# A change to a kernel

A Trainium2 kernel in Tile for eight cores. Each change is traced through the code before it is run; then its result is given, and at the end why.

## The inputs

From the reference program:

~~~python
kernel_name = 'mk_xattn_ffn_d1_seqx_r8_085450'
~~~

The reference program's inputs, by name, type and shape, before any split over the cores:

~~~text
x: bfloat16 [4, 256, 256]
ctx_1024: bfloat16 [4, 256, 128]
L0_xattn_in_proj_w: bfloat16 [256, 128]
L0_xattn_conv_w: bfloat16 [256, 1, 4]
L0_xattn_conv_b: bfloat16 [256]
L0_xattn_x_proj_w: bfloat16 [40, 256]
L0_xattn_dt_proj_w: bfloat16 [256, 8]
L0_xattn_dt_proj_b: bfloat16 [256]
L0_xattn_A_log: bfloat16 [256, 16]
L0_xattn_D: bfloat16 [256]
L0_ffn_router_w: bfloat16 [64, 256]
L0_ffn_w_gate: bfloat16 [64, 128, 256]
L0_ffn_w_up: bfloat16 [64, 128, 256]
L0_ffn_w_down: bfloat16 [64, 256, 128]
~~~

## The kernel

This version passes the check below.

~~~python
import ml_dtypes
import numpy as np
import concourse.bass as bass
from concourse import mybir
from concourse.masks import make_identity
from concourse.libnrt import PhysicalAddress, get_dma_mask_from_physical, logical_to_physical_core_id
ACT = mybir.ActivationFunctionType
OP = mybir.AluOpType
BF = mybir.dt.bfloat16
F32 = mybir.dt.float32
I32 = mybir.dt.int32
ENG = mybir.EngineType
CAP = 32
PIECES = (((0, 128),), ((0, 48), (48, 48), (96, 32)))
def input_shard_spec():
    ab = ("core_a", "core_b")
    return {
        "x": (ab, None, None),
        "ctx_1024": (ab, None, None),
        "L0_xattn_dt_proj_w": ("hbm", None),
        "L0_xattn_dt_proj_b": ("hbm",),
        "L0_xattn_A_log": ("hbm", None),
        "L0_xattn_D": ("hbm",),
    }
def route(arm, rank):
    dst = logical_to_physical_core_id(arm.logical - arm.logical % 8 + rank)
    return PhysicalAddress.from_phys(dst), get_dma_mask_from_physical(int(arm) % 128, dst)
def kernel(tc, ins, outs):
    nc = tc.nc
    V, S, G, T = nc.vector, nc.scalar, nc.gpsimd, nc.tensor
    out = outs[0]
    pid = nc.vector.partition_id()
    half = pid % 2
    other = 1 - half
    bf = lambda a: np.ascontiguousarray(a, dtype=np.float32).astype(ml_dtypes.bfloat16)
    eye = np.eye(128, dtype=np.float32)
    c_exp = nc.inline_tensor(bf(np.repeat(eye, 16, axis=1)), name="c_exp")
    pp = np.arange(128)
    cc_ = np.zeros((128, 137), np.float32)
    cc_[:, 136] = pp % 32 + 1
    cc_[:, 0:128] = pp[:, None] < pp[None, :]
    cc_[:, 128:136] = (pp[:, None] // 16) == np.arange(8)[None, :]
    c_cst = nc.inline_tensor(bf(cc_), name="c_cst")
    c_iot = nc.inline_tensor(bf(np.tile(np.repeat(np.arange(CAP) + 1.0, 8)[None, :], (128, 1))), name="c_iot")
    with tc.manual_schedule(
        engines={ENG.Activation, ENG.DVE, ENG.PE, ENG.Pool}
    ), tc.sbuf_pool(name="cst", bufs=1) as P, tc.sbuf_pool(name="wrk", bufs=2) as W, tc.psum_pool(
        name="ps", bufs=2
    ) as PS:
        def sb(shape, dt, name):
            return P.tile(shape, dt, name=name)
        def bank(tag, dt=F32, bufs=None):
            return PS.tile([128, 512 if dt == F32 else 1024], dt, name=tag, tag=tag, bufs=bufs)
        cst = sb([128, 137], BF, "cst")
        iot_ = sb([128, 256], BF, "iot")
        ctx = sb([128, 2, 128], BF, "ctx")
        inw = sb([128, 2, 128], BF, "inw")
        xp2 = sb([128, 2, 256], BF, "xp2")
        xr = sb([128, 256], BF, "xr")
        cw = sb([128, 2, 4], BF, "cw")
        cbias = sb([128, 2], BF, "cbias")
        xp = sb([40, 256], BF, "xp")
        dtw = sb([128, 8], BF, "dtw")
        dtb = sb([128, 1], BF, "dtb")
        alog = sb([128, 16], BF, "alog")
        dsk = sb([128, 1], BF, "dsk")
        E = sb([128, 2048], BF, "E")
        rw = sb([64, 256], BF, "rw")
        wgn = sb([128, 8, 256], BF, "wgn")
        wun = sb([128, 8, 256], BF, "wun")
        wdn = sb([128, 2, 8, 128], BF, "wdn")
        slot = sb([128, 1], F32, "slot")
        idb = sb([128, 128], BF, "idb")
        idf = sb([128, 128], F32, "idf")
        ldg = nc.gpsimd.dma_start
        ld = nc.sync.dma_start
        ldg = nc.gpsimd.dma_start
        ldg(out=ctx[:], in_=ins["ctx_1024"][0].rearrange("(c p) d -> p c d", p=128))
        make_identity(nc, idb[:])
        idn = idb[:]
        ones = sb([128, 1], BF, "ones")
        G.memset(ones[:], 1.0)
        tri = cst[:, 0:128]
        s8 = cst[:, 128:136]
        iot = iot_[:].rearrange("p (s e) -> p s e", e=8)
        zero = sb([128, 512], BF, "zero")
        V.memset(zero[:], 0.0)
        def warm(n, cols=512):
            dum = PS.tile([128, 512], F32, name="dum", tag="D", bufs=1)
            for _ in range(n):
                T.matmul(dum[:, 0:cols], zero[:, 0:128], zero[:, 0:cols], start=True, stop=True)
        scr = sb([128, 16], BF, "scr")
        V.memset(scr[:, bass.ds(half, 1)], 0.0)
        V.memset(scr[:, bass.ds(other, 1)], 0.0)
        warm(4)
        hT = sb([128, 259], BF, "hT")
        G.memset(hT[:, 0:3], 0.0)
        ldg(out=cbias[:], in_=ins["L0_xattn_conv_b"].rearrange("(c p) -> p c", p=128), allow_slow_non_contiguous=True)
        ldg(out=dtb[:], in_=ins["L0_xattn_dt_proj_b"].rearrange("(p o) -> p o", o=1))
        ldg(out=dsk[:], in_=ins["L0_xattn_D"].rearrange("(p o) -> p o", o=1))
        ld(out=cw[:], in_=ins["L0_xattn_conv_w"].rearrange("(c p) o k -> p c (o k)", p=128))
        ld(out=inw[:], in_=ins["L0_xattn_in_proj_w"].rearrange("(c p) d -> p c d", p=128))
        ld(out=alog[:], in_=ins["L0_xattn_A_log"][:, :])
        ld(out=dtw[:], in_=ins["L0_xattn_dt_proj_w"][:, :])
        ld(out=xp[:], in_=ins["L0_xattn_x_proj_w"][:, :])
        ld(out=rw[:], in_=ins["L0_ffn_router_w"][:, :])
        ld(out=xp2[:], in_=ins["x"][0].rearrange("(s p) d -> p s d", s=2))
        ld(out=E[:], in_=c_exp[:])
        ld(out=cst[:], in_=c_cst[:])
        ld(out=iot_[:], in_=c_iot[:])
        own = bass.ds(nc.sync.partition_id() * 8, 8)
        ld(out=wgn[:], in_=ins["L0_ffn_w_gate"][own].rearrange("e i h -> i e h"))
        ld(out=wun[:], in_=ins["L0_ffn_w_up"][own].rearrange("e i h -> i e h"))
        for c in range(2):
            ld(out=wdn[:, c], in_=ins["L0_ffn_w_down"][own, c * 128 : c * 128 + 128, :].rearrange("e p i -> p e i"))
        yg = [sb([128, 128], BF, f"yg{c}") for c in range(2)]
        yr = sb([128, 128], BF, "yr")
        xnb = sb([128, 256], BF, "xnb")
        xna = sb([128, 8, 256], BF, "xna")
        pk = sb([128, 192], BF, "pk")
        pkr = sb([128, 192], BF, "pkr")
        G.memset(pk[:, 128:192], 0.0)
        by_kind = lambda t: t[:, 0:128].rearrange("p (s k e) -> p k s e", k=2, e=8)
        pcs = [by_kind(pk)[:, c] for c in range(2)]
        pcr = sb([128, 8, 8], BF, "pcr")
        pkT = sb([128, 128], BF, "pkT")
        ptr = nc.dram_tensor("ptr", [16, 8, 128], BF)
        rept = sb([128, 2, 2, 8, 128], BF, "rept")
        part, rp = ([[sb([128, 8, w], BF, f"{nm}{th}{o}") for o, w in PIECES[th]] for th in range(2)] for nm in ("part", "rp"))
        fin = [[sb([128, w], BF, f"fin{th}{o}") for o, w in PIECES[th]] for th in range(2)]
        fina = [sb([128, 8, 128], BF, f"fina{th}") for th in range(2)]
        eps = sb([128, 1], F32, "eps")
        G.memset(eps[:], 1e-5)
        make_identity(nc, idf[:])
        NDA = 5
        dA = [sb([128, 2, 256], F32, f"dA{k}") for k in range(NDA)]
        for k in range(NDA):
            G.memset(dA[k][:, :, 0:1], 0.0)
        for th in range(2):
            G.memset(fina[th][:], 0.0)
        with tc.collective(
            replica_groups=[list(range(8))],
            shared_outs=[yr[:], xna[:], pcr[:], ptr[:], *[t[:] for t in rp[0] + rp[1]], pkr[:], *[t[:] for t in fina]],
            sems=14,
        ) as cc:
            s_y, s_x0, s_x1, s_p, s_c, s_s, *s_rf = cc.sems
            s_r, s_f = ((v[:1], v[1:]) for v in (s_rf[:4], s_rf[4:]))
            def send(dst, src_of, sem, rank_of):
                for arm in tc.SwitchCoreId([ENG.Pool], n=128):
                    r = arm.logical % 8
                    to = rank_of(r)
                    if to is not None:
                        pa, mask = route(arm, to)
                        cc.remote_dma(dst(r), src_of(r), remote_sem=sem, pid=pa.pnc, routing_id=pa.rid, dma_engine_mask=mask)
            dgD = sb([128, 128], BF, "dgD")
            S.preload_act_table_set("natural_log_exp_and_others")
            aneg = sb([128, 16], BF, "aneg")
            aexp = sb([128, 16], F32, "aexp")
            S.activation(aexp[:], alog[:], ACT.Exp)
            S.activation(aneg[:], aexp[:], ACT.Copy, scale=-1.0)
            S.preload_act_table_set("silu_and_others")
            dg = [sb([128, 4, 128], BF, f"dg{c}") for c in range(2)]
            for c in range(2):
                for k in range(4):
                    V.tensor_scalar(out=dg[c][:, k], in0=idn, scalar1=cw[:, c, k : k + 1], scalar2=None, op0=OP.mult)
            wk = sb([128, 2, 4, 128], BF, "wk")
            px = [bank("B"), bank("B")]
            pw = [bank("A"), bank("A")]
            ph = bank("T", BF)
            pt = bank("T", BF)
            dwT = sb([8, 128], BF, "dwT")
            warm(5, 128)
            T.matmul(pw[0][:], inw[:, 0], dg[0][:].rearrange("p k e -> p (k e)"), start=True, stop=True)
            for c in range(2):
                T.transpose(ph[:, c * 128 : c * 128 + 128], ctx[:, c], idn)
            T.matmul(pw[1][:], inw[:, 1], dg[1][:].rearrange("p k e -> p (k e)"), start=True, stop=True)
            T.transpose(pt[0:8, 128:256], dtw[:], idn)
            for k in range(0, 4, 2):
                V.tensor_copy(out=wk[:, 0, k : k + 2].rearrange("p k e -> p (k e)"), in_=pw[0][:, k * 128 : k * 128 + 256])
                if k == 0:
                    V.tensor_copy(out=hT[:, 3:259], in_=ph[:, 0:256])
            S.activation(wk[:, 1].rearrange("p k e -> p (k e)"), pw[1][:], ACT.Copy)
            V.tensor_copy(out=dwT[:], in_=pt[0:8, 128:256])
            EA = sb([128, 2048], BF, "EA")
            def ea(eng, lo, hi):
                eng.tensor_tensor(
                    out=EA[:, lo * 16 : hi * 16].rearrange("p (d n) -> p d n", n=16),
                    in0=E[:, lo * 16 : hi * 16].rearrange("p (d n) -> p d n", n=16),
                    in1=aneg[:].unsqueeze(1).to_broadcast([128, hi - lo, 16]),
                    op=OP.mult,
                )
            ea(G, 32, 128)
            for c in range(2):
                for k in range(4):
                    T.matmul(px[c][:, 0:256], wk[:, c, k], hT[:, k : k + 256], start=k == 0, stop=k == 3)
            pm = bank("A")
            for c in range(2):
                T.matmul(pm[:, c * 128 : c * 128 + 128], xp[0:8, c * 128 : c * 128 + 128], dwT[:], start=True, stop=True)
            for j in range(2):
                T.transpose(pt[:, j * 40 : j * 40 + 40], xp[:, j * 128 : j * 128 + 128], idn[0:40, 0:40])
            rst = sb([64, 6], F32, "rst")
            rmv = sb([64, 2], F32, "rmv")
            V.bn_stats(out=rst[:], in_=rw[:])
            V.bn_aggr(out=rmv[:], in_=rst[:])
            rwc = sb([64, 256], F32, "rwc")
            for c, h in enumerate((half, other)):
                V.tensor_scalar(
                    out=rwc[:, c * 128 : c * 128 + 128], in0=rw[:, bass.ds(h * 128, 128)], scalar1=rmv[:, 0:1], scalar2=None,
                    op0=OP.subtract,
                )
            zst = sb([128, 6], F32, "zst")
            mvz = sb([128, 2], F32, "zmv")
            rsz = sb([128, 1], F32, "rsz")
            V.bn_stats(out=zst[:], in_=xp2[:, bass.ds(half, 1), :].rearrange("p s d -> p (s d)"))
            mT = sb([128, 2, 128], BF, "mT")
            V.tensor_copy(out=mT[:].rearrange("p c d -> p (c d)"), in_=pm[:, 0:256])
            lB = sb([128, 2, 2, 8, 16], BF, "lB")
            for j in range(2):
                V.tensor_copy(
                    out=lB[:, j],
                    in_=pt[:, 0:80].rearrange("p (c m) -> p c m", c=2)[:, :, 8 + 16 * j : 24 + 16 * j].unsqueeze(2).to_broadcast([128, 2, 8, 16]),
                )
            V.tensor_copy(out=xr[:], in_=xp2[:, bass.ds(half, 1), :].rearrange("p s d -> p (s d)"))
            u = sb([128, 2, 256], BF, "u")
            for c in range(2):
                S.activation(u[:, c], px[c][:, 0:256], ACT.Silu, bias=cbias[:, c : c + 1])
            S.preload_act_table_set("natural_log_exp_and_others")
            pd = bank("A")
            for c in range(2):
                T.matmul(pd[:, 0:256], mT[:, c], u[:, c], start=c == 0, stop=c == 1)
            pbc = bank("B")
            for j in range(2):
                for c in range(2):
                    T.matmul(
                        pbc[:, j * 256 : j * 256 + 256], lB[:, j, c].rearrange("p r n -> p (r n)"), u[:, c],
                        start=c == 0, stop=c == 1,
                    )
            warm(2, 256)
            sa = sb([128, 256], F32, "sa")
            dt = sb([128, 256], BF, "dt")
            dtu = sb([128, 256], BF, "dtu")
            BC = sb([128, 2, 256], BF, "BC")
            uo = sb([128, 256], BF, "uo")
            ts = slice(0, 128), slice(128, 256)
            for t in ts:
                V.tensor_scalar(out=sa[:, t], in0=pd[:, t], scalar1=dtb[:], scalar2=30.0, op0=OP.add, op1=OP.min)
            for t in ts:
                S.activation(sa[:, t], sa[:, t], ACT.Exp)
            V.tensor_copy(out=BC[:, 0], in_=pbc[:, 0:256])
            V.tensor_copy(out=uo[:], in_=u[:, bass.ds(half, 1), :].rearrange("p a l -> p (a l)"))
            for t in ts:
                S.activation(sa[:, t], sa[:, t], ACT.Ln, bias=1.0)
            ea(V, 0, 32)
            for t in ts:
                V.scalar_tensor_tensor(out=dt[:, t], in0=pd[:, t], scalar=dtb[:], in1=sa[:, t], op0=OP.add, op1=OP.max)
            for t in ts:
                V.tensor_tensor(out=dtu[:, t], in0=dt[:, t], in1=uo[:, t], op=OP.mult)
            S.activation(BC[:, 1], pbc[:, 256:512], ACT.Copy)
            dskf = sb([128, 1], F32, "dskf")
            S.activation(dskf[:], dsk[:], ACT.Copy)
            S.activation(dgD[:], idn, ACT.Copy, scale=dskf[:])
            V.bn_aggr(out=mvz[:], in_=zst[:])
            szT = sb([128, 256], BF, "szT")
            wgT = sb([128, 2, 8, 128], BF, "wgT")
            wuT = sb([128, 2, 8, 128], BF, "wuT")
            wdT = sb([128, 8, 256], BF, "wdT")
            def tr_gu(src, dst, kc, es, eng=None):
                p = bank("T", BF)
                n = len(es)
                for k, e in enumerate(es):
                    T.transpose(p[:, k * 128 : k * 128 + 128], src[:, e, kc * 128 : kc * 128 + 128], idn)
                to = dst[:, kc, es[0] : es[0] + n].rearrange("p e i -> p (e i)"), p[:, 0 : n * 128]
                if eng is None:
                    return to
                evict(*to, eng)
            def tr_d(q):
                p = bank("T", BF)
                for k in range(4):
                    for hc in range(2):
                        T.transpose(p[:, k * 256 + hc * 128 : k * 256 + hc * 128 + 128], wdn[:, hc, 4 * q + k], idn)
                return wdT[:, 4 * q : 4 * q + 4].rearrange("p e h -> p (e h)"), p[:]
            def evict(dst, src, eng):
                if eng == "S":
                    S.activation(dst, src, ACT.Copy)
                else:
                    V.tensor_copy(out=dst, in_=src)
            NCH = 8
            yps = PS.tile([128, 2, 128], F32, name="yps", tag="Y", bufs=1)
            state = {}
            bb = BC[:, 0:1, :].to_broadcast([128, 2, 256])
            def grow(w, ch, d, p, ks=(0, 1)):
                for k in ks:
                    g = 2 * ch + k
                    T.matmul(p[:, k * 256 : k * 256 + 256], w[:, g * 128 : g * 128 + 128], d[:], start=True, stop=True)
            def decay(ch, pa, ks=slice(0, 2)):
                S.activation(dA[ch % NDA][:, ks, 1:256], pa[:].rearrange("p (k l) -> p k l", k=2)[:, ks, 1:256], ACT.Exp)
            def inject(ch, pu):
                dU = W.tile([128, 2, 256], BF, name="dU", bufs=3)
                S.activation(dU[:].rearrange("p k l -> p (k l)"), pu[:], ACT.Copy)
                G.tensor_tensor(out=state[ch][1][:], in0=dU[:], in1=bb, op=OP.mult)
            def begin(ch):
                state[ch] = [dA[ch % NDA], W.tile([128, 2, 256], BF, name="db", bufs=5)]
            def front(ch, tag="B"):
                begin(ch)
                pa = bank("A")
                pu = bank(tag)
                grow(E, ch, dtu, pu)
                grow(EA, ch, dt, pa)
                inject(ch, pu)
                decay(ch, pa)
            def scan_part(ch, st, ks):
                da, db = state[ch]
                V.tensor_tensor_scan(
                    out=st[:, ks].rearrange("p k l -> p (k l)"), data0=da[:, ks].rearrange("p k l -> p (k l)"),
                    data1=db[:, ks].rearrange("p k l -> p (k l)"), initial=0.0, op0=OP.mult, op1=OP.add,
                )
            def scan(ch):
                st = W.tile([128, 2, 256], BF, name="st", bufs=5)
                scan_part(ch, st, slice(0, 2))
                state[ch] = st
            def start():
                begin(0)
                begin(1)
                pa = bank("A"), bank("A")
                pu = bank("B"), bank("T")
                grow(EA, 0, dt, pa[0])
                grow(E, 0, dtu, pu[0], (0,))
                pu1 = bank("B")
                grow(E, 1, dtu, pu1)
                grow(E, 0, dtu, pu[1], (1,))
                grow(EA, 1, dt, pa[1])
                decay(0, pa[0], slice(0, 1))
                inject(1, pu1)
                decay(0, pa[0], slice(1, 2))
                decay(1, pa[1])
                st = W.tile([128, 2, 256], BF, name="st", bufs=5)
                for k in range(2):
                    V.tensor_tensor(out=state[0][1][:, k], in0=pu[k][:, k * 256 : k * 256 + 256], in1=BC[:, 0], op=OP.mult)
                for k in range(2):
                    scan_part(0, st, slice(k, k + 1))
                state[0] = st
            def back(ch, eng):
                m = W.tile([128, 2, 256], BF, name="m", bufs=4)
                eng.tensor_tensor(out=m[:], in0=state[ch][:], in1=BC[:, 1:2, :].to_broadcast([128, 2, 256]), op=OP.mult)
                state[ch] = m
            def back_mm(ch, last=False):
                m = state[ch]
                for k in range(2):
                    g = 2 * ch + k
                    for h in range(2):
                        T.matmul(
                            yps[:, h, 8 * g : 8 * g + 8], m[:, k, h * 128 : h * 128 + 128], s8,
                            start=False, stop=last and k == 1, skip_group_check=True,
                        )
            gz = sb([128, 256], F32, "gz")
            xc = sb([128, 256], F32, "xc")
            nm = sb([128, 1], F32, "nm")
            sz = sb([128, 256], BF, "sz")
            nmz = sb([128, 1], F32, "nmz")
            nrs = sb([128, 1], F32, "nrs")
            lrs = sb([128, 1], F32, "lrs")
            lo, hi = [0, 1, 2, 3], [4, 5, 6, 7]
            start()
            front(2, "T")
            front(3)
            warm(1)
            scan(1)
            front(4)
            warm(1)
            for h in range(2):
                T.matmul(yps[:, h], uo[:, h * 128 : h * 128 + 128], dgD[:], start=h == 0, stop=False, skip_group_check=True)
            scan(2)
            back(0, V)
            front(5)
            warm(1)
            scan(3)
            back(1, V)
            front(6)
            back_mm(0)
            warm(1)
            S.activation(lrs[:], mvz[:, 1:2], ACT.Ln, bias=eps[:])
            S.activation(rsz[:], lrs[:], ACT.Exp, scale=-0.5)
            S.activation(nmz[:], rsz[:], ACT.Copy, scale=mvz[:, 0:1])
            S.activation(lrs[:], lrs[:], ACT.Copy, scale=-0.5)
            S.activation(nrs[:], rsz[:], ACT.Copy, scale=-1.0)
            scan(4)
            back(2, V)
            back(3, G)
            front(7)
            back_mm(1)
            S.activation(nm[:], mvz[:, 0:1], ACT.Copy, scale=-1.0)
            S.activation(gz[:], xr[:], ACT.Exp, bias=nmz[:], scale=nrs[:])
            S.activation(xc[:], xr[:], ACT.Identity, bias=nm[:])
            S.activation(gz[:], gz[:], ACT.Ln, bias=1.0)
            S.activation(gz[:], gz[:], ACT.Exp, bias=lrs[:], scale=-1.0)
            tr_gu(wgn, wgT, 0, lo, "S")
            warm(1)
            scan(5)
            back_mm(2)
            warm(1)
            tr_gu(wgn, wgT, 0, hi, "S")
            warm(1)
            scan(6)
            back(4, V)
            back(5, G)
            back_mm(3)
            warm(4)
            tr_gu(wgn, wgT, 1, lo, "S")
            back_mm(4)
            warm(1)
            G.tensor_tensor(out=sz[:], in0=xc[:], in1=gz[:], op=OP.mult)
            G.tensor_copy(out=slot[:], in_=cst[:, 136:137])
            scan(7)
            back(6, V)
            prw = bank("A")
            for c in range(2):
                T.transpose(prw[:, c * 64 : c * 64 + 64], rwc[:, c * 128 : c * 128 + 128], idf[0:64, 0:64])
            rwT = sb([128, 2, 64], F32, "rwT")
            S.activation(rwT[:].rearrange("p c e -> p (c e)"), prw[:, 0:128], ACT.Copy)
            back_mm(5)
            psz = bank("A", BF)
            for h in range(2):
                T.transpose(psz[:, h * 128 : h * 128 + 128], sz[:, h * 128 : h * 128 + 128], idn)
            S.activation(szT[:], psz[:, 0:256], ACT.Copy)
            back_mm(6)
            back(7, V)
            back_mm(7, True)
            tr_gu(wgn, wgT, 1, hi, "S")
            tr_gu(wun, wuT, 0, list(range(8)), "S")
            warm(1)
            for c, h in ((1, other), (0, half)):
                V.tensor_tensor(
                    out=yg[c][:], in0=yps[:, bass.ds(h, 1), :].rearrange("p a d -> p (a d)"), in1=szT[:, bass.ds(h * 128, 128)], op=OP.mult
                )
            send(lambda r: yr[:], lambda r: yg[1][:], s_y, lambda r: r ^ 1)
            cc.wait_inc(s_y, 16, acquire=[yr[:]])
            xh = sb([128, 2, 128], F32, "xh")
            pxn = [bank("B"), bank("B")]
            st2 = sb([128, 2, 6], F32, "st2")
            x1T = sb([128, 2, 128], F32, "x1T")
            plg = PS.tile([128, 512], F32, name="plg", tag="Y", bufs=1)
            def resid(c):
                y = yr if c else yg[0]
                V.tensor_tensor(out=xh[:, c], in0=xr[:, bass.ds((other if c else half) * 128, 128)], in1=y[:], op=OP.add)
                T.transpose(pxn[c][:, 0:128], xh[:, c], idf[:])
            resid(0)
            pwu = bank("T", BF)
            def tr_wu1(es):
                for e in es:
                    T.transpose(pwu[:, e * 128 : e * 128 + 128], wun[:, e, 128:256], idn)
            tr_wu1(lo)
            V.bn_stats(out=st2[:, 0], in_=xh[:, 0])
            resid(1)
            tr_wu1(hi)
            V.tensor_copy(out=x1T[:, 0], in_=pxn[0][:, 0:128])
            T.matmul(plg[:, 0:64], x1T[:, 0], rwT[:, 0], start=True, stop=False)
            V.bn_stats(out=st2[:, 1], in_=xh[:, 1])
            mv2 = sb([128, 2], F32, "mv2")
            rs2 = sb([128, 1], F32, "rs2")
            V.bn_aggr(out=mv2[:], in_=st2[:].rearrange("p c s -> p (c s)"))
            S.activation(x1T[:, 1], pxn[1][:, 0:128], ACT.Copy)
            S.activation(rs2[:], mv2[:, 1:2], ACT.Ln, bias=eps[:])
            S.activation(rs2[:], rs2[:], ACT.Exp, scale=-0.5)
            T.matmul(plg[:, 0:64], x1T[:, 1], rwT[:, 1], start=False, stop=True)
            lg = plg[:, 0:64]
            wd0 = tr_d(0)
            S.activation(wuT[:, 1].rearrange("p e i -> p (e i)"), pwu[:], ACT.Copy)
            m8 = sb([128, 8], F32, "m8")
            rep = sb([128, 64], F32, "rep")
            sel = sb([128, 64], BF, "sel")
            nmx = sb([128, 1], F32, "nmx")
            def normal(c):
                V.tensor_scalar(
                    out=xnb[:, c * 128 : c * 128 + 128], in0=xh[:, c], scalar1=mv2[:, 0:1], scalar2=rs2[:], op0=OP.subtract, op1=OP.mult
                )
            def spread(c):
                cc.remote_dma_broadcast_einops(
                    xna[:, :, c * 128 : c * 128 + 128], xnb[:, c * 128 : c * 128 + 128], remote_sem=(s_x0, s_x1)[c], repeat="R t h -> S t R h"
                )
            V.max(out=m8[:], in_=lg)
            normal(0)
            spread(0)
            V.match_replace(out=rep[:], in_to_replace=m8[:], in_values=lg, imm_value=-3.0e38)
            V.tensor_tensor(out=sel[:], in0=rep[:], in1=lg, op=OP.not_equal)
            ppos = bank("A")
            T.matmul(ppos[:, 0:64], tri, sel[:], start=True, stop=True)
            V.scalar_tensor_tensor(out=nmx[:], in0=m8[:, 0:1], scalar=-1.0, in1=rs2[:], op0=OP.mult, op1=OP.mult)
            normal(1)
            V.scalar_tensor_tensor(
                out=pcs[0], in0=ppos[:, 0:64].rearrange("p (s e) -> p s e", e=8), scalar=1.0,
                in1=sel[:].rearrange("p (s e) -> p s e", e=8), op0=OP.add, op1=OP.mult,
            )
            cc.remote_dma_broadcast_einops(pcr[:], pcs[0], remote_sem=s_p, rearrange="R t S e -> S t R e")
            spread(1)
            pcn = bank("A")
            T.matmul(pcn[0:1, 0:64], ones[:], sel[:], start=True, stop=True)
            ex = sb([128, 64], F32, "ex")
            sm = sb([128, 1], F32, "sm")
            S.activation(ex[:], lg, ACT.Exp, bias=nmx[:], scale=rs2[:], accum_out=sm[:])
            S.preload_act_table_set("silu_and_others")
            evict(*wd0, "V")
            V.reciprocal(out=sm[:], in_=sm[:])
            V.scalar_tensor_tensor(
                out=pcs[1], in0=ex[:].rearrange("p (s e) -> p s e", e=8), scalar=sm[:],
                in1=sel[:].rearrange("p (s e) -> p s e", e=8), op0=OP.mult, op1=OP.mult,
            )
            wd1 = tr_d(1)
            warm(1)
            ppk = bank("A", BF)
            T.transpose(ppk[:, 0:128], pk[:, 0:128], idn)
            S.activation(pkT[:], ppk[:, 0:128], ACT.Copy)
            S.activation(pk[0:1, 128:192], pcn[0:1, 0:64], ACT.Copy)
            cc.remote_dma_broadcast_einops(ptr[:], pkT[:], remote_sem=s_c, rearrange="R (S m) t -> S m R t")
            warm(1)
            cc.wait_inc(s_p, 16, acquire=[pcr[:]])
            cc.wait_inc(s_x0, 16, acquire=[xna[:, :, 0:128]])
            cc.wait_inc(s_x1, 16, acquire=[xna[:, :, 128:256]])
            oh = sb([128, 8, CAP, 8], BF, "oh")
            xg = sb([128, 2, 2, 8, 4, CAP], BF, "xg")
            hm = sb([128, 2, 8, 4, CAP], BF, "hm")
            pwT = sb([128, 2, 8, 128], BF, "pwT")
            def onehot(r0, r1):
                rs = slice(r0, r1, 2)
                n = len(range(r0, r1, 2))
                V.tensor_tensor(
                    out=oh[:, rs], in0=iot.unsqueeze(1).to_broadcast([128, n, CAP, 8]),
                    in1=pcr[:, rs].unsqueeze(2).to_broadcast([128, n, CAP, 8]), op=OP.is_equal,
                )
            pgs = {}
            def gather_mm(k, kcs=(0, 1)):
                r = 2 * (k % 4) + k // 4
                if k not in pgs:
                    pgs[k] = bank("BABATYDB"[k], bufs=1 if k in (5, 6) else None)
                for c in kcs:
                    kc = c ^ r % 2
                    T.matmul(
                        pgs[k][:, kc * 256 : kc * 256 + 256], xna[:, r, c * 128 : c * 128 + 128], oh[:, r].rearrange("p s e -> p (s e)"),
                        start=True, stop=True,
                    )
            def gather_out(k, eng):
                src = pgs[k][:].rearrange("p (k s e) -> p k e s", k=2, e=8)
                dst = xg[:, :, k // 4, :, k % 4, :]
                if eng == "S":
                    S.activation(dst, src, ACT.Copy)
                else:
                    V.tensor_copy(out=dst, in_=src)
            def experts(rh, qs=(0, 1)):
                for q in qs:
                    pg = bank("A")
                    pu = bank("B")
                    for wt, p in ((wgT, pg), (wuT, pu)):
                        for j in range(4):
                            e = 4 * q + j
                            for kc in range(2):
                                T.matmul(
                                    p[:, j * 128 : j * 128 + 128], wt[:, kc, e], xg[:, kc, rh, e].rearrange("p r s -> p (r s)"),
                                    start=kc == 0, stop=kc == 1,
                                )
                    sg = W.tile([128, 512], BF, name="sg", bufs=2)
                    S.activation(sg[:], pg[:], ACT.Silu)
                    V.tensor_tensor(
                        out=hm[:, rh, 4 * q : 4 * q + 4].rearrange("p e r s -> p (e r s)"), in0=sg[:], in1=pu[:], op=OP.mult
                    )
            def scatter_w(rh, step):
                rs = slice(rh, 8, 2)
                dst = pwT[:, :, 4 * rh : 4 * rh + 4]
                if step == 0:
                    V.tensor_scalar(out=dst, in0=rept[:, 0, :, rs], scalar1=slot[:], scalar2=None, op0=OP.is_equal)
                else:
                    V.tensor_tensor(out=dst, in0=dst, in1=rept[:, 1, :, rs], op=OP.mult)
            def down(r, tag, eng):
                py = bank(tag, bufs=1 if tag in "YD" else None)
                for q in range(2):
                    for j in range(4):
                        e = 4 * q + j
                        T.matmul(
                            py[32 * j : 32 * j + 32, q * 256 : q * 256 + 256], hm[:, r // 4, e, r % 4, :], wdT[:, e],
                            start=True, stop=True, tile_position=(0, 32 * j),
                        )
                ys = W.tile([128, 512], BF, name="ys", bufs=8)
                if len(eng) == 2:
                    for q in range(2):
                        evict(ys[:, q * 256 : q * 256 + 256], py[:, q * 256 : q * 256 + 256], eng[q])
                else:
                    evict(ys[:], py[:], eng)
                return ys
            def combine(th, j, k, n, tag, engs):
                o, w = PIECES[th][j]
                pc = bank(tag, bufs=1 if tag in "YD" else None)
                for b in range(n):
                    for q in range(2):
                        T.matmul(
                            pc[:, b * 2 * w : b * 2 * w + 2 * w], pwT[:, q, 4 * th + k + b],
                            yss[4 * th + k + b][:, q * 256 : q * 256 + 256].rearrange("p (c h) -> p c h", c=2)[:, :, o : o + w],
                            start=q == 0, stop=q == 1,
                        )
                p = part[th][j][:, 2 * k : 2 * k + 2 * n].rearrange("p s h -> p (s h)")
                m = 2 * n * w // len(engs)
                for c, eng in enumerate(engs):
                    evict(p[:, c * m : c * m + m], pc[:, c * m : c * m + m], eng)
            def exchange(th, j):
                cc.remote_dma_broadcast_einops(
                    rp[th][j][:], part[th][j][:], remote_sem=s_r[th][j], rearrange="R t S h -> S t R h"
                )
            pfs = {}
            def total(th, j, tag):
                pf = pfs[th, j] = bank(tag, bufs=1 if tag in "YD" else None)
                o, w = PIECES[th][j]
                for r in range(8):
                    T.matmul(pf[:, 0:w], idn, rp[th][j][:, r], start=r == 0, stop=r == 7)
            def total_out(th, j):
                o, w = PIECES[th][j]
                V.tensor_tensor(
                    out=fin[th][j][:], in0=pfs[th, j][:, 0:w], in1=xres[:, th, o : o + w], op=OP.add
                )
            def spill():
                key = sb([1, 64], F32, "key")
                eid = sb([1, 64], I32, "eid")
                top = sb([1, 64], F32, "top")
                topi = sb([1, 64], I32, "topi")
                ov = sb([1, 64], F32, "ov")
                nov = sb([1, 1], F32, "nov")
                novi = sb([1, 1], I32, "novi")
                G.iota(eid[:], pattern=[[1, 64]], base=0, channel_multiplier=0)
                V.tensor_copy(out=key[:], in_=eid[:])
                V.scalar_tensor_tensor(out=key[:], in0=cnt[:], scalar=64.0, in1=key[:], op0=OP.mult, op1=OP.add)
                for k in range(8):
                    V.max(out=top[:, 8 * k : 8 * k + 8], in_=key[:])
                    V.match_replace(out=key[:], in_to_replace=top[:, 8 * k : 8 * k + 8], in_values=key[:], imm_value=-1.0)
                V.tensor_copy(out=topi[:], in_=top[:])
                V.tensor_scalar(out=topi[:], in0=topi[:], scalar1=63, scalar2=None, op0=OP.bitwise_and)
                V.tensor_scalar(out=ov[:], in0=cnt[:], scalar1=float(CAP), scalar2=None, op0=OP.is_gt)
                V.tensor_reduce(out=nov[:], in_=ov[:], op=OP.add, axis=mybir.AxisListType.X)
                V.tensor_copy(out=novi[:], in_=nov[:])
                cov = sb([128, 2, 64], F32, "cov")
                xnn = sb([128, 256], BF, "xnn")
                xnT = sb([128, 2, 2, 128], BF, "xnT")
                far = xna[:].rearrange("p (b s) h -> p b s h", s=2)[:, bass.ds(pid // 2, 1), bass.ds(other, 1), :].rearrange("p b s h -> p (b s h)")
                for w, (k, x, order) in enumerate(((pk, xnb[:], (half, other)), (pkr, far, (other, half)))):
                    kind = by_kind(k)
                    V.scalar_tensor_tensor(
                        out=cov[:, w].rearrange("p (s e) -> p s e", e=8), in0=kind[:, 0], scalar=float(CAP), in1=kind[:, 1], op0=OP.is_gt, op1=OP.mult
                    )
                    for c, h in enumerate(order):
                        V.tensor_copy(out=xnn[:, bass.ds(h * 128, 128)], in_=x[:, c * 128 : c * 128 + 128])
                    p = bank("T", BF)
                    for c in range(2):
                        T.transpose(p[:, c * 128 : c * 128 + 128], xnn[:, c * 128 : c * 128 + 128], idn)
                    V.tensor_copy(out=xnT[:, w].rearrange("p c t -> p (c t)"), in_=p[:, 0:256])
                n = nc.values_load(novi[0:1, 0:1], min_val=1, max_val=62, skip_runtime_bounds_check_because="1024 pairs twice, over 32 each")
                ws = sb([128, 3, 256], BF, "ws")
                wsT = sb([128, 3, 2, 128], BF, "wsT")
                hs = sb([128, 128], BF, "hs")
                with tc.For_i(0, n, 1) as i:
                    e = nc.values_load(topi[0:1, bass.ds(i, 1)], min_val=0, max_val=63, skip_runtime_bounds_check_because="six bits")
                    ld(out=ws[:, 0], in_=ins["L0_ffn_w_gate"][bass.ds(e, 1)].rearrange("a i h -> i (a h)"))
                    ld(out=ws[:, 1], in_=ins["L0_ffn_w_up"][bass.ds(e, 1)].rearrange("a i h -> i (a h)"))
                    ld(
                        out=ws[:, 2].rearrange("p (c i) -> p c i", c=2),
                        in_=ins["L0_ffn_w_down"][bass.ds(e, 1)].rearrange("a (c p) i -> p (a c) i", p=128),
                    )
                    p = bank("T", BF)
                    for k in range(3):
                        for c in range(2):
                            T.transpose(p[:, (2 * k + c) * 128 : (2 * k + c) * 128 + 128], ws[:, k, c * 128 : c * 128 + 128], idn)
                    S.activation(wsT[:].rearrange("p k c i -> p (k c i)"), p[:, 0:768], ACT.Copy)
                    for w, h in enumerate((half, other)):
                        pg = bank("A")
                        for k in range(2):
                            for c in range(2):
                                T.matmul(pg[:, k * 128 : k * 128 + 128], wsT[:, k, c], xnT[:, w, c], start=c == 0, stop=c == 1)
                        S.activation(hs[:], pg[:, 0:128], ACT.Silu)
                        V.tensor_tensor(out=hs[:], in0=hs[:], in1=pg[:, 128:256], op=OP.mult)
                        py = bank("B")
                        T.matmul(py[:, 0:256], hs[:], wsT[:, 2].rearrange("p c h -> p (c h)"), start=True, stop=True)
                        xo = xres[:, bass.ds(h, 1), :].rearrange("p s d -> p (s d)")
                        V.scalar_tensor_tensor(
                            out=xo, in0=py[:, bass.ds(half * 128, 128)], scalar=cov[:, w, bass.ds(e, 1)], in1=xo, op0=OP.mult, op1=OP.add
                        )
            def give(th, j):
                o, w = PIECES[th][j]
                cc.remote_dma_broadcast_einops(
                    fina[th][:, :, o : o + w], fin[th][j][:], remote_sem=s_f[th][j], repeat="R p f -> S p R f"
                )
            onehot(0, 4)
            onehot(4, 8)
            send(lambda r: pkr[:], lambda r: pk[:], s_s, lambda r: r ^ 1)
            for c in range(2):
                for k in range(2):
                    gather_mm(k, (c,))
            gather_mm(2)
            gather_mm(3)
            onehot(1, 8)
            for k in range(4):
                gather_out(k, "SV"[k % 2])
            cc.wait_inc(s_c, 16, acquire=[ptr[:]])
            rows_e = ptr[:].rearrange("(k q j) r t -> k j q (r t)", k=2, q=2)
            for k in range(2):
                for j in range(4):
                    ld(
                        out=rept[32 * j : 32 * j + 32, k].rearrange("p q r t -> p q (r t)"),
                        in_=rows_e[k, j].unsqueeze(0).to_broadcast([32, 2, 1024]),
                    )
            cc.wait_inc(s_s, 16, acquire=[pkr[:]])
            for k in range(4, 8):
                gather_mm(k)
                gather_out(k, "SV"[k % 2])
            evict(*wd1, "V")
            experts(0)
            scatter_w(0, 0)
            experts(1, (0,))
            scatter_w(0, 1)
            yss = [down(0, "Y", "S"), down(1, "D", "S"), down(2, "A", "S"), down(3, "B", "V")]
            scatter_w(1, 0)
            experts(1, (1,))
            scatter_w(1, 1)
            xres = sb([128, 2, 128], F32, "xres")
            for c, h in enumerate((half, other)):
                V.tensor_tensor(
                    out=xres[:, bass.ds(h, 1), :].rearrange("p s d -> p (s d)"),
                    in0=xp2[:, bass.ds(h, 1), bass.ds(half * 128, 128)].rearrange("p s d -> p (s d)"), in1=yg[c][:], op=OP.add,
                )
            cnt = sb([1, 64], F32, "cnt")
            V.tensor_tensor(out=cnt[:], in0=pk[0:1, 128:192], in1=pkr[0:1, 128:192], op=OP.max)
            mx = sb([1, 8], F32, "mx")
            V.max(out=mx[:], in_=cnt[:])
            most = sb([1, 1], I32, "most")
            V.tensor_copy(out=most[:], in_=mx[:, 0:1])
            combine(0, 0, 0, 2, "T", "S")
            combine(0, 0, 2, 2, "Y", "S")
            exchange(0, 0)
            yss += [down(4, "D", "V"), down(5, "A", "S"), down(6, "B", "V"), down(7, "Y", "S")]
            nmost = nc.values_load(most[0:1, 0:1], min_val=0, max_val=128, skip_runtime_bounds_check_because="a count of 128 tokens")
            combine(1, 0, 0, 2, "T", "V")
            combine(1, 1, 0, 2, "D", "S")
            combine(1, 2, 0, 2, "A", "S")
            combine(1, 0, 2, 2, "B", "V")
            cc.wait_inc(s_r[0][0], 16, acquire=[rp[0][0][:]])
            exchange(1, 0)
            combine(1, 1, 2, 2, "T", "S")
            exchange(1, 1)
            combine(1, 2, 2, 2, "A", "V")
            exchange(1, 2)
            total(0, 0, "Y")
            with tc.If(nmost > CAP):
                spill()
            total_out(0, 0)
            give(0, 0)
            for j in range(3):
                cc.wait_inc(s_r[1][j], 16, acquire=[rp[1][j][:]])
            for j in range(3):
                total(1, j, "BAB"[j])
                total_out(1, j)
                give(1, j)
            rows = out[:, :, :].rearrange("b (s p) f -> p s b f", s=2)
            for th in range(2):
                for sem in s_f[th]:
                    cc.wait_inc(sem, 16, acquire=[fina[th][:]])
                nc.sync.dma_start(out=rows[:, th], in_=fina[th][:].rearrange("p (b c) f -> p b (c f)", c=2))
~~~

## The check

Each version is built for the chip and then run in the instruction-level simulator with its race detector on. The run must end, and the outputs must be finite and agree with the reference within bounds. A version can fail by a data race, a semaphore race, a deadlock, NaN or inf, wrong values, a read of memory that it has not written, or a refusal by the build. The simulator fills memory that was never written with NaN and refuses most reads of bytes that still belong to an earlier tile. Tile gives a tile its slot at its first write; tiles of one tag take their slots in the order in which the code first writes them, while other ready work may be reordered; a deadlock over slots is found when the kernel is built.

## Change 1, to the kernel above

~~~diff
--- before.py
+++ after.py
@@ -506,7 +506,7 @@
             )
             wd1 = tr_d(1)
             warm(1)
-            ppk = bank("A", BF)
+            ppk = bank("Y", BF, bufs=1)
             T.transpose(ppk[:, 0:128], pk[:, 0:128], idn)
             S.activation(pkT[:], ppk[:, 0:128], ACT.Copy)
             S.activation(pk[0:1, 128:192], pcn[0:1, 0:64], ACT.Copy)
@@ -621,6 +621,8 @@
                 ov = sb([1, 64], F32, "ov")
                 nov = sb([1, 1], F32, "nov")
                 novi = sb([1, 1], I32, "novi")
+                cnt = sb([1, 64], F32, "cnt")
+                V.tensor_tensor(out=cnt[:], in0=pk[0:1, 128:192], in1=pkr[0:1, 128:192], op=OP.max)
                 G.iota(eid[:], pattern=[[1, 64]], base=0, channel_multiplier=0)
                 V.tensor_copy(out=key[:], in_=eid[:])
                 V.scalar_tensor_tensor(out=key[:], in0=cnt[:], scalar=64.0, in1=key[:], op0=OP.mult, op1=OP.add)
@@ -694,6 +696,23 @@
             for k in range(4):
                 gather_out(k, "SV"[k % 2])
             cc.wait_inc(s_c, 16, acquire=[ptr[:]])
+            xres = sb([128, 2, 128], F32, "xres")
+            pidg = G.partition_id()
+            halfg = pidg % 2
+            otherg = 1 - halfg
+            for c, h in enumerate((halfg, otherg)):
+                G.tensor_tensor(
+                    out=xres[:, bass.ds(h, 1), :].rearrange("p s d -> p (s d)"),
+                    in0=xp2[:, bass.ds(h, 1), bass.ds(halfg * 128, 128)].rearrange("p s d -> p (s d)"), in1=yg[c][:], op=OP.add,
+                )
+            cc.wait_inc(s_s, 16, acquire=[pkr[:]])
+            over = sb([1, 2, 64], F32, "over")
+            for c, k in enumerate((pk, pkr)):
+                G.tensor_scalar(out=over[:, c], in0=k[0:1, 128:192], scalar1=float(CAP), scalar2=None, op0=OP.is_gt)
+            sum_over = sb([1, 1], F32, "sum_over")
+            G.tensor_reduce(out=sum_over[:], in_=over[:].rearrange("p c e -> p (c e)"), op=OP.add, axis=mybir.AxisListType.XYZWC)
+            over_i = sb([1, 1], I32, "over_i")
+            G.tensor_copy(out=over_i[:], in_=sum_over[:])
             rows_e = ptr[:].rearrange("(k q j) r t -> k j q (r t)", k=2, q=2)
             for k in range(2):
                 for j in range(4):
@@ -701,7 +720,6 @@
                         out=rept[32 * j : 32 * j + 32, k].rearrange("p q r t -> p q (r t)"),
                         in_=rows_e[k, j].unsqueeze(0).to_broadcast([32, 2, 1024]),
                     )
-            cc.wait_inc(s_s, 16, acquire=[pkr[:]])
             for k in range(4, 8):
                 gather_mm(k)
                 gather_out(k, "SV"[k % 2])
@@ -714,23 +732,11 @@
             scatter_w(1, 0)
             experts(1, (1,))
             scatter_w(1, 1)
-            xres = sb([128, 2, 128], F32, "xres")
-            for c, h in enumerate((half, other)):
-                V.tensor_tensor(
-                    out=xres[:, bass.ds(h, 1), :].rearrange("p s d -> p (s d)"),
-                    in0=xp2[:, bass.ds(h, 1), bass.ds(half * 128, 128)].rearrange("p s d -> p (s d)"), in1=yg[c][:], op=OP.add,
-                )
-            cnt = sb([1, 64], F32, "cnt")
-            V.tensor_tensor(out=cnt[:], in0=pk[0:1, 128:192], in1=pkr[0:1, 128:192], op=OP.max)
-            mx = sb([1, 8], F32, "mx")
-            V.max(out=mx[:], in_=cnt[:])
-            most = sb([1, 1], I32, "most")
-            V.tensor_copy(out=most[:], in_=mx[:, 0:1])
             combine(0, 0, 0, 2, "T", "S")
             combine(0, 0, 2, 2, "Y", "S")
             exchange(0, 0)
             yss += [down(4, "D", "V"), down(5, "A", "S"), down(6, "B", "V"), down(7, "Y", "S")]
-            nmost = nc.values_load(most[0:1, 0:1], min_val=0, max_val=128, skip_runtime_bounds_check_because="a count of 128 tokens")
+            nover = nc.values_load(over_i[0:1, 0:1], min_val=0, max_val=128, skip_runtime_bounds_check_because="128 comparisons")
             combine(1, 0, 0, 2, "T", "V")
             combine(1, 1, 0, 2, "D", "S")
             combine(1, 2, 0, 2, "A", "S")
@@ -742,7 +748,7 @@
             combine(1, 2, 2, 2, "A", "V")
             exchange(1, 2)
             total(0, 0, "Y")
-            with tc.If(nmost > CAP):
+            with tc.If(nover > 0):
                 spill()
             total_out(0, 0)
             give(0, 0)
~~~

### Trace

1. The hunks in order.
 - Hunk 1: `ppk = bank("A", BF)` becomes `bank("Y", BF, bufs=1)`, so a PSUM tag changes for a [128,1024] bf16 tile.
 - Hunk 2: `cnt` [1,64] F32 and its `V.tensor_tensor` max are now made inside `spill()`.
 - Hunk 3: after the `s_c` wait, `xres` is now written by Pool with registers `halfg`, `otherg`. The `s_s` wait follows, then new Pool work on `over`, `sum_over`, `over_i`.
 - Hunk 4: the old `s_s` wait is removed from below the `rept` loads.
 - Hunk 5: the Vector `xres`, `cnt`, `mx` and `most` go; `nover` is loaded from `over_i`.
 - Hunk 6: the branch tests `nover > 0`.

2. PSUM size for `ppk`. 1024 bf16 elements are 2048 bytes, one bank, the same as `plg` [128,512] F32 under tag "Y". The tags total A 2, B 2, T 2, Y 1, D 1, which is 8 banks, as before. `bufs=1` matches the other "Y" tiles, and no bank is added.

3. Does `ppk` wait on a tile that cannot be released? "Y" is first written in the order `yps`, `plg`, `ppk`, `pgs[5]`, `down(0)`, the second `combine(0, ...)`, `down(7)`, `total(0, 0)`.
 - `plg` is read through `lg` by `V.max`, `match_replace`, `sel`, and `S.activation(ex[:], lg, ...)`.
 - That last reader stands above `T.transpose(ppk...)`. It needs `nmx` and `rs2`, which come from Vector and Scalar work that does not need `ppk`.
 - The transpose already needs `pcs[1]`, which needs `ex` and `sm`, so the extra wait follows an edge that existed already.
 - Nothing after it reads `lg`. `ppk` is then read once by `S.activation(pkT[:], ppk[:, 0:128], ...)`, before `gather_mm(5)` in code. No cycle here.

4. Tag "A" with one tile fewer. The sequence is now `ppos`, `pcn`, `pgs[1]`, `pgs[3]`, then `experts`.
 - `pgs[1]` takes the slot of `ppos`, last read by the `pcs[0]` instruction on Vector.
 - `pgs[3]` takes the slot of `pcn`, last read by `S.activation(pk[0:1, 128:192], pcn[0:1, 0:64], ...)`.
 - Both reads precede in code, and neither depends on a gather. The first `experts` tile needs `pgs[1]` drained by `gather_out(1, "V")`, which comes earlier. The order holds.

5. Written bits in bank "Y". The PSUM page of the Trainium skill says that a narrow transpose overwrites and does not accumulate, and that a `first_mm` matmul clears the bits of its bank. The 128 columns form even, aligned pairs. `pgs[5]` is written by `start=True, stop=True` matmuls into columns 0–255 and 256–511, each of which overwrites. No residue of `ppk` or `plg` can be added.

6. `xres` on Pool. Operands: `xp2` bf16 SBUF, `yg[c]` bf16 SBUF, `xres` F32 SBUF. The same page bars Pool from PSUM; none of these three is in PSUM.
 - Who defines the index? `pidg = G.partition_id()` lives on the engine that uses it, unlike `half`, which is Vector's.
 - Core 0: c=0 gives h=0 and columns 0:128; c=1 gives h=1 and columns 0:128. Core 5: halfg=1, so c=0 gives h=1 and columns 128:256; c=1 gives h=0 and columns 128:256. These are the old expressions under new names, so the values match.
 - Both halves of `xres` are written over the two trips, and `h` stays within 0..1.

7. Readers of `xres`: `spill` reads and writes it on Vector, and `total_out` reads it on Vector. Both come later in code, through the same tile, so Tile orders Vector behind Pool. `yg` was written by Vector long before, and the remote send only reads `yg[1]`, so two reads coexist. `total_out` names `xres` at call time, after it is assigned. Closed.

8. The earlier `s_s` wait. Could two cores wait on each other? `send(lambda r: pkr[:], lambda r: pk[:], s_s, lambda r: r ^ 1)` is issued before the `s_c` wait on each core. It needs only `pk`, complete after `S.activation(pk[0:1, 128:192], ...)`.
 - Nothing between the old and new wait position feeds the partner's send: the skipped lines are only local `rept` loads.
 - One send per core raises `s_s`, one wait of 16 consumes it, and no second increment exists. The wait stays single.

9. `over` on Pool. `over[:, c]` is [1,64], and `k[0:1, 128:192]` is [1,64] bf16. Row 0 of `pk` comes from `pcn`, and row 0 of `pkr` comes after `acquire=[pkr[:]]`. Both trips together fill all 128 elements. Counts up to 128 are exact in bf16, and 32 is compared exactly.

10. The reduce. Input is [1,128] F32, output [1,1] F32, `axis=XYZWC`, add.
 - Does the engine allow an axis that includes partitions? The GPSIMD page of the Trainium skill makes it the engine for cross-partition reduction. With one partition, the partition step adds nothing.
 - The sum is an integer of at most 128, F32 throughout, so there is no low-precision accumulation.
 - How the builder treats unused axis letters is not in the printed lines. This is residual uncertainty, not a finding.
 - Pool neighbours: the two `tensor_scalar` both feed `tensor_reduce`, which feeds `tensor_copy`. All touch partition 0, hence one Q7 core, and Tile records the read-after-write edges. The integer copy of a whole number is exact.

11. The branch. Old: max over experts of max(`pk`, `pkr`) above 32. New: number of counts above 32 in the two rows is positive. These are the same predicate. `nover` lies in 0..128, as its bounds state.
 - `over_i` is written before `values_load` in code, and the load keeps its place.

12. `cnt` inside `spill`. It is local, written by Vector before `key` and before `ov` read it. `pk` and `pkr` are unchanged after acquisition, so the values are the old ones. No other printed line uses `cnt`, `mx`, `most` or `nmost`. When the branch is not taken, nobody needs `cnt`.

13. Weighing. No tag cycle, missing writer, second increment or changed value was found. The riskiest new access is Pool's read of `pkr` in the `over` loop, closed by `cc.wait_inc(s_s, 16, acquire=[pkr[:]])` placed directly above it. What remains is the build's acceptance of the Pool comparison and the `XYZWC` reduce, whose operands are legal in engine and memory. The forecast is that the version passes.

Verdict before the run: it passes the check (chance of passing: 86 in 100).

### Result

The version passed the check.

## Why change 1 passed

A near version read memory that it had not written, or went out of bounds:

~~~text
concourse.bass_interp.WorkerFailure: Worker process crashed during simulation: 1 (exit code 1), 4 (exit code 1), 5 (exit code 1), 6 (exit code 1), 7 (exit code 1), 8 (exit code 1)
Worker 1 raised RuntimeError: Attempt to read data for sbuf tensor pkr_172 (id: 37) accessed memory that's uninitialized
(The other workers' errors are in this exception's `raised`, and on stderr.)
~~~

From that version to this one:

~~~diff
--- before.py
+++ after.py
@@ -706,4 +706,5 @@
                     in0=xp2[:, bass.ds(h, 1), bass.ds(halfg * 128, 128)].rearrange("p s d -> p (s d)"), in1=yg[c][:], op=OP.add,
                 )
+            cc.wait_inc(s_s, 16, acquire=[pkr[:]])
             over = sb([1, 2, 64], F32, "over")
             for c, k in enumerate((pk, pkr)):
@@ -720,5 +721,4 @@
                         in_=rows_e[k, j].unsqueeze(0).to_broadcast([32, 2, 1024]),
                     )
-            cc.wait_inc(s_s, 16, acquire=[pkr[:]])
             for k in range(4, 8):
                 gather_mm(k)
~~~

The place that could most easily have broken is Pool's new early read of `pkr`, in `G.tensor_scalar(out=over[:, c], in0=k[0:1, 128:192], ...)` on the second trip, where `k` is `pkr`. The partner core fills `pkr` through the send on `s_s`; nothing local writes it. What keeps the read right is `cc.wait_inc(s_s, 16, acquire=[pkr[:]])` printed above that loop.

The rule is a settled fact of the tools. `wait_inc` by default executes nothing and holds no engine; of this core's accesses to the buffers in `acquire=`, only the later ones wait for the count. So its place in the code relative to the reader decides everything.

In the near version the same line stood below the `rept` loads, after the Pool read. That read carried no wait for the count, and the simulator stopped on it: "Attempt to read data for sbuf tensor pkr_172 (id: 37) accessed memory that's uninitialized". The message names the tensor but not the instruction; the reader is the Pool comparison, since it is the only access to `pkr` between the two places of the wait, and every later reader stands below both.

In the starting kernel the line stood in the lower place safely, because the first reader, the Vector `cnt` maximum, came after it. Moving the declaration up makes no cycle with the partner: it holds nothing itself, and on each core the send on `s_s`, which reads only that core's `pk`, stands above the Pool comparison that now waits for the count.

On a chip. No chip run of this version is shown, and a pass in the simulator leaves that open.

The trace in hindsight. Step 9 decided it, reading row 0 of `pkr` "after `acquire=[pkr[:]]`", and step 13 named that read as the riskiest and the line that closes it. The near version shows that this was the live risk. Recounted: 64 + 64 = 128 comparisons, eight PSUM banks, and "Y" order `yps`, `plg`, `ppk`, `pgs[5]`, `down(0)`, the second `combine`, `down(7)`, `total` agree with the code. Step 10 left the builder's treatment of `XYZWC` open; the pass settles that the build accepts that reduce, and the Pool comparison that step 13 doubted. It also settles that moving `ppk` to "Y" makes no slot cycle.

To carry over. When a change adds an earlier reader of a buffer that another core fills, check that the `wait_inc` naming that buffer in `acquire=` stands above the new reader, since it holds only later accesses.
